# A change to a kernel

A Trainium2 kernel in Tile for eight cores. Each change is traced through the code before it is run; then its result is given, and at the end why.

## The inputs

From the reference program:

~~~python
kernel_name = 'mk_macaron_d1_jaxref_r8_5bdc24'
~~~

The reference program's inputs, by name, type and shape, before any split over the cores:

~~~text
L0_attn_x: bfloat16 [1, 2048, 256]
L0_attn_Wq: bfloat16 [256, 256]
L0_attn_Wk: bfloat16 [256, 256]
L0_attn_Wv: bfloat16 [256, 256]
L0_attn_Wo: bfloat16 [256, 256]
L0_ffn_gate_w: bfloat16 [64, 256]
L0_ffn_w_gate: bfloat16 [64, 96, 256]
L0_ffn_w_up: bfloat16 [64, 96, 256]
L0_ffn_w_down: bfloat16 [64, 256, 96]
~~~

## The kernel

This version passes the check below. Parts that the changes do not touch are left out, as marked.

~~~python
import math
import numpy as np
import concourse.bass as bass
from concourse import mybir
F32 = mybir.dt.float32
BF16 = mybir.dt.bfloat16
AF = mybir.ActivationFunctionType
ALU = mybir.AluOpType
GROUPS = [list(range(8))]
S, D, E, F, H, DK = 2048, 256, 64, 96, 16, 16
NCH, CH, OWN = 4, 512, 64
CAP = 2 * S * 8 // E
QMAX, KMAX = 560.0, 140.0
DEN_LO, DEN_HI = 1e-30, 1e34
# ... lines 15 to 22 left out
def kernel(tc, ins, outs):
    nc = tc.nc
    PSUM = bass.MemoryType.PSUM
# ... lines 26 to 40 left out
    inv = np.exp(-math.log(10000.0) * np.arange(0, DK, 2, dtype=np.float32) / DK).astype(np.float32)
    fr_np = np.arange(S, dtype=np.float32)[:, None] * inv[None, :]
    rope_np = np.concatenate([np.cos(fr_np), -np.sin(fr_np), np.sin(fr_np)], axis=1).astype(np.float32)
    rope_np = np.ascontiguousarray(rope_np.reshape(NCH, 8, OWN, 24))
# ... lines 45 to 52 left out
    from contextlib import ExitStack
    with ExitStack() as es:
        cst = es.enter_context(tc.sbuf_pool(name="cst", bufs=1))
        wk = es.enter_context(tc.sbuf_pool(name="wk", bufs=2))
        ps = es.enter_context(tc.tile_pool(name="ps", bufs=1, space=PSUM))
        def mmtile(shape, dtype=F32, name="mm"):
            return ps.tile(shape, dtype, name=name, tag="mm", bufs=7)
        xpair = cst.tile([128, 2, D], BF16, name="xpair")
# ... lines 61 to 67 left out
        gwn = cst.tile([E, D], BF16, name="gwn")
        nc.scalar.dma_start(out=gwn[:], in_=ins["L0_ffn_gate_w"][:, :])
        wgn = cst.tile([128, 6, D], BF16, name="wgn")
        nc.sync.dma_start(out=wgn[:], in_=ins["L0_ffn_w_gate"].rearrange("e f d -> (e f) d").rearrange("(p j) d -> p j d", j=6))
        wun = cst.tile([128, 6, D], BF16, name="wun")
# ... lines 73 to 77 left out
        sel = seltri[:, 0:512].rearrange("p (c m) -> p c m", c=4)
        tri = seltri[:, 512:640]
        summ = seltri[:, 640:896].rearrange("p (b m) -> p b m", b=4)
        wdn = cst.tile([128, 2, 8, F], BF16, name="wdn")
        for k in range(2):
            nc.sync.dma_start(out=wdn[:, k], in_=ins["L0_ffn_w_down"].rearrange("e (k d) f -> k d e f", k=2)[k])
        wan = cst.tile([128, 4, 2, D], BF16, name="wan")
        rope = cst.tile([OWN, NCH, 24], F32, name="rope")
        xown = cst.tile([OWN, NCH, D], BF16, name="xown")
        def late_loads(after):
# ... lines 88 to 91 left out
            ds.append(nc.sync.dma_start(
                out=xown[:],
                in_=x[0].rearrange("(c r i) d -> i r c d", c=NCH, r=8)[:, bass.ds(pid_sp, 1), :, :].rearrange("i r c d -> i (r c) d"),
            ))
            for t, nm in enumerate(["Wq", "Wk", "Wv", "Wo"]):
                ds.append(nc.sync.dma_start(out=wan[:, t], in_=ins["L0_attn_" + nm].rearrange("(k p) d -> p k d", p=128)))
            for d in ds:
                tc.add_manual_dep(d.ins, after.ins.name, mybir.DependencyInfo(mybir.DependencyClass.Sync, mybir.DependencyReason.DATA), reason="loads behind the first exchange")
# ... lines 100 to 103 left out
        ones = cst.tile([128, CH], BF16, name="ones")
# ... lines 105 to 108 left out
        wdT = cst.tile([128, 6, D], BF16, name="wdT")
        wqkvT = cst.tile([128, 2, 3, D], BF16, name="wqkvT")
        woT = cst.tile([128, 2, D], BF16, name="woT")
        xT = {(st, c): cst.tile([128, 8, 2 * OWN], BF16, name=f"xT{st}_{c}") for st in (1, 3) for c in range(NCH)}
        wr1 = cst.tile([128, 8, OWN], BF16, name="wr1")
        nc.vector.memset(wr1[:], 0.0)
        wr3 = [cst.tile([8, 8, OWN], BF16, name=f"wr3_{c}") for c in range(NCH)]
        yr = {(st, c): cst.tile([128, 4, D], BF16, name=f"yr{st}_{c}") for st in (1, 3) for c in range(NCH)}
        qkvT = [cst.tile([128, 3, 8, OWN], BF16, name=f"qkvT{c}") for c in range(NCH)]
        for c in range(NCH):
            nc.vector.memset(qkvT[c][0:64, 2], 0.0)
        cr = [cst.tile([OWN, 8, 32], BF16, name=f"cr{c}") for c in range(NCH)]
        fr = [cst.tile([OWN, 8, D], BF16, name=f"fr{c}") for c in range(NCH)]
        flags = cst.tile([16, 8, 4], BF16, name="flags")
        okay = cst.tile([128, NCH, 10], BF16, name="okay")
        nc.vector.memset(okay[:], 1.0)
        limit = cst.tile([OWN, 2], F32, name="limit")
        nc.vector.memset(limit[:, 0:1], QMAX)
        nc.vector.memset(limit[:, 1:2], KMAX)
        shared = [t[:] for t in [flags, *xT.values(), wr1, *wr3, *yr.values(), *qkvT, *cr, *fr]]
        V = [cst.tile([128, 4, 2, 17], BF16, name=f"V{c}") for c in range(NCH)]
        for c in range(NCH):
            nc.vector.memset(V[c][:, :, :, 16:17], 1.0)
        x1 = cst.tile([OWN, NCH, D], F32, name="x1")
        x2 = cst.tile([OWN, NCH, D], F32, name="x2")
        cp = [0]
        def evac(o, i):
            cp[0] += 1
            if cp[0] % 2:
                nc.vector.tensor_copy(o, i)
            else:
                nc.scalar.copy(o, i)
        def prep_gate():
            p = mmtile([128, 2, E], BF16, "pgw")
            for k in range(2):
                nc.tensor.transpose(p[:, k, :], gwn[:, k * 128:(k + 1) * 128], identb[:E, :E])
            nc.vector.tensor_copy(gwT[:], p[:])
        def prep_gu(which):
            for j0 in range(0, 6, 2):
                for src, dst in (((wgn, wgT), (wun, wuT))[which],):
                    p = mmtile([128, 2, 2, 128], BF16, "pw")
                    for j in range(2):
                        for k in range(2):
                            nc.tensor.transpose(p[:, j, k, :], src[:, j0 + j, k * 128:(k + 1) * 128], identb[:])
                    nc.scalar.copy(dst[:, j0:j0 + 2], p[:])
        def prep_down():
            for j0 in range(0, 6, 2):
                p = mmtile([128, 2, D], BF16, "pd")
                for j in range(2):
                    for k in range(2):
                        v = wdn[:, k].rearrange("d e (a j) -> d e a j", j=6)[:, :, :, j0 + j]
                        nc.tensor.transpose(p[:, j, k * 128:(k + 1) * 128], v, identb[:])
                nc.vector.tensor_copy(wdT[:, j0:j0 + 2], p[:])
        def prep_attn():
            for t in range(4):
                for k in range(2):
# ... lines 165 to 181 stand in the diff
        cc = fast.enter_context(tc.collective(replica_groups=GROUPS, shared_outs=shared, sems=4 + 1 + 4 + 4 + 8 + 4 + 4 + 4 + 1, stream="all"))
        free = list(cc.sems)
        slow = []
        def send(*legs):
            if slow:
                with tc.collective(replica_groups=GROUPS, shared_outs=[leg[0] for leg in legs], sems=1, stream="slow") as one:
                    (s0,) = one.sems
                    tot = sum(one.remote_dma_broadcast_einops(dst, src, remote_sem=s0, **{kind: pat}) for dst, src, kind, pat in legs)
                    one.wait_inc(s0, tot, acquire=[leg[0] for leg in legs])
                return None
            s0 = free.pop()
            tot = 0
            for dst, src, kind, pat in legs:
                tot += cc.remote_dma_broadcast_einops(dst, src, remote_sem=s0, **{kind: pat})
            return s0, tot
        def recv(s, *dst):
            if s is None:
                return
            cc.wait_inc(s[0], s[1], acquire=list(dst))
        sx, sw, sy, sq, sc_, sf = {}, {}, {}, {}, {}, {}
# ... lines 202 to 207 stand in the diff
        def layernorm(src, dst):
            st = wk.tile([OWN, 6], F32, name="bnst")
# ... lines 210 to 217 stand in the diff
            m8 = wk.tile([128, 2, 8], F32, name="m8")
            nm = wk.tile([128, 2], F32, name="nm")
            ex = wk.tile([128, 2, E], F32, name="ex")
            sm = wk.tile([128, 2], F32, name="sm")
            rp = wk.tile([128, 2, E], F32, name="rp")
            rc = wk.tile([128, 2], F32, name="rc")
            pr = wk.tile([128, 2, E], F32, name="pr")
            wt = wk.tile([128, 2, E], BF16, name="wt")
# ... lines 226 to 236 stand in the diff
            nc.vector.tensor_tensor(wt[:n, :q], pr[:n, :q], mk[:n, :q], op=ALU.mult)
            return wt
        wkp1 = cst.tile([128, CH], BF16, name="wkp1")
        xs1 = cst.tile([128, NCH, 2, OWN], BF16, name="xs1")
        def route1_a():
            st = wk.tile([128, 2, 6], F32, name="bnst2")
            mv = wk.tile([128, 2, 2], F32, name="bnmv2")
            for q in range(2):
# ... lines 245 to 251 stand in the diff
                p = mmtile([128, 2, 128], F32, "pxt")
                for k in range(2):
                    nc.tensor.transpose(p[:, k, :], xn[:, k * 128:(k + 1) * 128], ident[:])
                (nc.scalar.copy, nc.vector.tensor_copy)[q](xs1[:, 2 * q:2 * q + 2], p[:].rearrange("p k (c i) -> p c k i", c=2))
                for c in (2 * q, 2 * q + 1):
                    sx[1, c] = send((xT[1, c][:], xs1[:, c].rearrange("p k i -> p (k i)"), "repeat", "R p f -> S p R f"))
                xf = wk.tile([128, 2, 128], F32, name="xf1")
                last = (nc.vector.tensor_copy, nc.scalar.copy)[q](xf[:], p[:])
                if q == 1:
                    late_loads(last)
                yield xf
        def route1_b(xfs, meanwhile):
            pl = mmtile([128, 2, E], F32, "plg")
# ... lines 265 to 271 stand in the diff
            for q in range(2):
                nc.tensor.transpose(pw[:, q], wt[:, q], identb[:])
            ws = cst.tile([E, NCH, OWN], BF16, name="ws1")
            nc.vector.tensor_copy(ws[:].rearrange("e (q h) i -> e q (h i)", q=2), pw[:])
            sw[1] = send(*[(wr1[32 * c:32 * c + 8], ws[:, c], "rearrange", "R (S e) i -> S e R i") for c in range(NCH)])
        def gate1():
            recv(sw[1], wr1[:])
# ... lines 279 to 285 stand in the diff
            co = wk.tile([128, 1], F32, name="capoff")
            nc.vector.tensor_scalar(out=co[:], in0=pt[:], scalar1=-1.0, scalar2=float(CAP), op0=ALU.mult, op1=ALU.add)
# ... lines 288 to 313 stand in the diff
        def gate3(c):
            recv(sw[3, c], wr3[c][:])
            wrf = wr3[c][:].rearrange("e r i -> e (r i)")
            ind = wk.tile([8, CH], BF16, name="ind3")
            nc.vector.tensor_single_scalar(ind[:], wrf, 0.0, op=ALU.is_gt)
            cs = wk.tile([8, CH], F32, name="cs3")
            nc.vector.tensor_tensor_scan(cs[:], ones[:8], ind[:], initial=(0.0 if c == 0 else cum[c - 1][:, CH - 1:CH]), op0=ALU.mult, op1=ALU.add)
            cum[c] = cs
            wkp = wk.tile([8, CH], BF16, name="wkp3")
# ... lines 323 to 396 stand in the diff
            for b in range(4):
                nc.tensor.matmul(p[:], lhsT=summ[:, b, :], rhs=yr[st, c][:, b, :], start=(b == 0), stop=(b == 3 and not last))
# ... lines 399 to 415 stand in the diff
            pqk = mmtile([OWN, 2 * D], F32, "pqk")
            pv = mmtile([OWN, D], F32, "pv")
            for k in range(2):
# ... lines 419 to 433 stand in the diff
            t2 = wk.tile([OWN, 32, 2, 8], F32, name="t2", bufs=1)
# ... lines 435 to 442 stand in the diff
                fit = wk.tile([OWN, 2], F32, name="fit")
                nc.vector.tensor_tensor(fit[:], top[:], limit[:], op=ALU.is_le)
                gt = wk.tile([OWN, OWN], BF16, name="gate")
                nc.vector.tensor_scalar(out=gt[:], in0=identb[:OWN, :OWN], scalar1=fit[:, 0:1], scalar2=fit[:, 1:2], op0=ALU.mult, op1=ALU.mult)
                nc.vector.tensor_copy(okay[:OWN, c, 8:10], fit[:])
                gate = gt[:]
            yield
# ... lines 450 to 457 stand in the diff
            pvt = mmtile([128, 4, 64], BF16, "pvt")
# ... lines 459 to 539 stand in the diff
                for j in range(2):
                    q = qkvT[c][32 * j:32 * j + 16, 0].rearrange("p r i -> p (r i)").rearrange("p (n b) -> p b n", b=4)[:, b, :]
                    def scores(kc):
                        sp = mmtile([128, CH], F32, "sp")
                        nc.tensor.matmul(sp[:], lhsT=q, rhs=qkvT[kc][32 * j:32 * j + 16, 1].rearrange("p r i -> p (r i)"), start=True, stop=True)
                        if kc < c:
                            return sp
                        t = wk.tile([128, CH], F32, name="th")
                        nc.vector.tensor_copy(t[:], sp[:])
                        nc.gpsimd.affine_select(out=t[:], in_=t[:], pattern=[[-1, CH]], compare_op=ALU.is_ge, fill=-3.0e38, base=b, channel_multiplier=4)
                        return t
                    mx = wk.tile([128, NCH], F32, name="smx")
                    for kc in range(c + 1):
                        nc.vector.tensor_reduce(out=mx[:, kc:kc + 1], in_=scores(kc)[:], op=ALU.max, axis=mybir.AxisListType.X)
                    nm = wk.tile([128, 1], F32, name="snm")
                    nc.vector.tensor_reduce(out=nm[:], in_=mx[:, :c + 1], op=ALU.max, axis=mybir.AxisListType.X)
                    nc.vector.tensor_scalar_mul(nm[:], nm[:], -0.25)
                    for kc in range(c + 1):
                        pe = wk.tile([128, CH], BF16, name="pT", bufs=9)
                        nc.scalar.activation(pe[:], scores(kc)[:], AF.Exp, scale=0.25, bias=nm[:])
                        pp = mmtile([128, 4, 128], BF16, "spp")
                        for kb in range(4):
                            nc.tensor.transpose(pp[:, kb], pe[:, kb * 128:(kb + 1) * 128], identb[:])
                        pt = wk.tile([128, CH], BF16, name="pT", bufs=9)
                        nc.vector.tensor_copy(pt[:], pp[:].rearrange("p k q -> p (k q)"))
                        for kb in range(4):
                            nc.tensor.matmul(o[:, b, j, :], lhsT=pt[:, kb * 128:(kb + 1) * 128], rhs=V[kc][:, kb, j, :],
# ... lines 567 to 596 stand in the diff
            next(ra, None)
            prep_gate()
# ... lines 599 to 647 stand in the diff
~~~

## The check

Each version is built for the chip and then run in the instruction-level simulator with its race detector on. The run must end, and the outputs must be finite and agree with the reference within bounds. A version can fail by a data race, a semaphore race, a deadlock, NaN or inf, wrong values, a read of memory that it has not written, or a refusal by the build. The simulator fills memory that was never written with NaN and refuses most reads of bytes that still belong to an earlier tile. Tile gives a tile its slot at its first write; tiles of one tag take their slots in the order in which the code first writes them, while other ready work may be reordered; a deadlock over slots is found when the kernel is built.

## Change 1, to the kernel above

~~~diff
--- before.py
+++ after.py
@@ -165,17 +165,18 @@
                     p = mmtile([128, D], BF16, "pa")
                     for kk in range(2):
                         nc.tensor.transpose(p[:, kk * 128:(kk + 1) * 128], wan[:, t, kk, k * 128:(k + 1) * 128], identb[:])
+                    yield
+                    put = nc.scalar.copy if k else nc.vector.tensor_copy
                     if t == 3:
-                        evac(woT[:, k], p[:])
-                        yield
-                        continue
-                    o = wqkvT[:, k, t, :].rearrange("p (j s a) -> p j s a", j=2, s=8)
-                    for j in range(2):
-                        if t < 2:
-                            evac(o[:, j].rearrange("p s (o m) -> p s o m", o=2),
-                                 p[:].rearrange("p (s j m o) -> p j s o m", s=8, j=2, o=2)[:, j])
-                        else:
-                            evac(o[:, j], p[:].rearrange("p (s j a) -> p j s a", s=8, j=2)[:, j])
+                        put(woT[:, k], p[:])
+                    else:
+                        o = wqkvT[:, k, t, :].rearrange("p (j s a) -> p j s a", j=2, s=8)
+                        for j in range(2):
+                            if t < 2:
+                                put(o[:, j].rearrange("p s (o m) -> p s o m", o=2),
+                                    p[:].rearrange("p (s j m o) -> p j s o m", s=8, j=2, o=2)[:, j])
+                            else:
+                                put(o[:, j], p[:].rearrange("p (s j a) -> p j s a", s=8, j=2)[:, j])
                     yield
         fast = ExitStack()
         es.enter_context(fast)
@@ -202,6 +203,7 @@
         def rstd(mv, n, m):
             ve = wk.tile([128, 2], F32, name="bnve")
             nc.vector.tensor_scalar_add(ve[:n, :m], mv, EPS)
+            yield
             rs = wk.tile([128, 2], F32, name="bnrs")
             nc.gpsimd.tensor_tensor(rs[:n, :m], ve[:n, :m], mhalf[:n, :m], op=ALU.pow)
             return rs
@@ -210,8 +212,15 @@
             nc.vector.bn_stats(st[:], src)
             mv = wk.tile([OWN, 2], F32, name="bnmv")
             nc.vector.bn_aggr(mv[:], st[:])
-            rs = rstd(mv[:, 1:2], OWN, 1)
+            rs = yield from rstd(mv[:, 1:2], OWN, 1)
+            yield
             nc.vector.tensor_scalar(out=dst, in0=src, scalar1=mv[:, 0:1], scalar2=rs[:OWN, 0:1], op0=ALU.subtract, op1=ALU.mult)
+        def finish(g):
+            while True:
+                try:
+                    next(g)
+                except StopIteration as e:
+                    return e.value
         def topk(pl, n, q):
             lg = wk.tile([128, 2, E], F32, name="lg")
             nc.vector.tensor_copy(lg[:n, :q], pl[:])
@@ -226,11 +235,15 @@
             for a in range(q):
                 nc.vector.max(m8[:n, a], lg[:n, a])
             nc.vector.tensor_scalar_mul(nm[:n, :q], m8[:n, :q, 0], -1.0)
+            yield
             for a in range(q):
                 nc.scalar.activation(ex[:n, a], lg[:n, a], AF.Exp, bias=nm[:n, a:a + 1], accum_out=sm[:n, a:a + 1])
+            yield
+            for a in range(q):
                 nc.vector.match_replace(out=rp[:n, a], in_to_replace=m8[:n, a], in_values=lg[:n, a], imm_value=-3.0e38)
             mk = wk.tile([128, 2, E], F32, name="mk")
             nc.vector.tensor_tensor(mk[:n, :q], lg[:n, :q], rp[:n, :q], op=ALU.is_gt)
+            yield
             nc.vector.reciprocal(rc[:n, :q], sm[:n, :q])
             for a in range(q):
                 nc.vector.tensor_scalar(out=pr[:n, a], in0=ex[:n, a], scalar1=rc[:n, a:a + 1], scalar2=1e-30, op0=ALU.mult, op1=ALU.max)
@@ -245,7 +258,7 @@
                 nc.vector.bn_stats(st[:, q], xpair[:, q])
             for q in range(2):
                 nc.vector.bn_aggr(mv[:, q], st[:, q])
-            rs = rstd(mv[:, :, 1], 128, 2)
+            rs = finish(rstd(mv[:, :, 1], 128, 2))
             for q in range(2):
                 xn = wk.tile([128, D], F32, name="xn")
                 nc.vector.tensor_scalar(out=xn[:], in0=xpair[:, q], scalar1=mv[:, q, 0:1], scalar2=rs[:, q:q + 1], op0=ALU.subtract, op1=ALU.mult)
@@ -265,7 +278,7 @@
             for q in range(2):
                 for k in range(2):
                     nc.tensor.matmul(pl[:, q], lhsT=xfs[q][:, k, :], rhs=gwT[:, k, :], start=(k == 0), stop=(k == 1))
-            wt = topk(pl, 128, 2)
+            wt = finish(topk(pl, 128, 2))
             meanwhile()
             yield
             pw = mmtile([E, 2, 128], BF16, "pwt")
@@ -279,7 +292,7 @@
             wrf = wr1[:].rearrange("e r i -> e (r i)")
             ind = wk.tile([128, CH], BF16, name="ind")
             nc.vector.tensor_single_scalar(ind[:], wrf, 0.0, op=ALU.is_gt)
-            cs = wk.tile([128, CH], F32, name="cs", bufs=1)
+            cs = wk.tile([128, CH], F32, name="th", bufs=2)
             nc.vector.tensor_tensor_scan(cs[:], ones[:], ind[:], initial=0.0, op0=ALU.mult, op1=ALU.add)
             pt = mmtile([128, 1], F32, "ptot")
             nc.tensor.matmul(pt[:], lhsT=low[:], rhs=cs[:, CH - 1:CH], start=True, stop=True)
@@ -288,26 +301,32 @@
             nc.vector.scalar_tensor_tensor(out=wkp1[:], in0=cs[:], scalar=co[:], in1=wrf, op0=ALU.is_le, op1=ALU.mult)
         def route3(c):
             xn = wk.tile([OWN, D], F32, name="xn3")
-            layernorm(x2[:, c, :], xn[:])
+            yield from layernorm(x2[:, c, :], xn[:])
             yield
             p = mmtile([128, 2, OWN], F32, "pxt")
             for k in range(2):
                 nc.tensor.transpose(p[:, k, :], xn[:, k * 128:(k + 1) * 128], ident[:OWN, :OWN])
+            yield
             xs = cst.tile([128, 2 * OWN], BF16, name=f"xs3_{c}")
             nc.scalar.copy(xs[:], p[:].rearrange("p a b -> p (a b)"))
+            yield
+            sx[3, c] = send((xT[3, c][:], xs[:], "repeat", "R p f -> S p R f"))
+            yield
             xf = wk.tile([128, 2, OWN], F32, name="xf")
             nc.vector.tensor_copy(xf[:], p[:])
-            sx[3, c] = send((xT[3, c][:], xs[:], "repeat", "R p f -> S p R f"))
             yield
             pl = mmtile([OWN, 1, E], F32, "plg")
             for k in range(2):
                 nc.tensor.matmul(pl[:, 0], lhsT=xf[:, k, :], rhs=gwT[:, k, :], start=(k == 0), stop=(k == 1))
-            wt = topk(pl, OWN, 1)
+            yield
+            wt = yield from topk(pl, OWN, 1)
             yield
             pw = mmtile([E, OWN], BF16, "pwt")
             nc.tensor.transpose(pw[:], wt[:OWN, 0], identb[:OWN, :OWN])
+            yield
             ws = cst.tile([E, OWN], BF16, name=f"ws3_{c}")
             nc.vector.tensor_copy(ws[:], pw[:])
+            yield
             sw[3, c] = send((wr3[c][:], ws[:], "rearrange", "R (S e) i -> S e R i"))
             yield
         cum = {}
@@ -323,74 +342,76 @@
             nc.vector.scalar_tensor_tensor(out=wkp[:], in0=cs[:], scalar=float(CAP), in1=wrf, op0=ALU.is_le, op1=ALU.mult)
             return wkp
         def moe(st, c, silu, late=0):
-            wkp = [None]
-            def gate():
-                if st == 3 and wkp[0] is None and (3, c) in sw:
-                    wkp[0] = gate3(c)
-            recv(sx[st, c], xT[st, c][:])
-            xt = xT[st, c]
-            hs = []
-            sc = None
-            held = []
+            hs = {}
+            state = {}
             def scores():
-                gate()
+                if st == 3:
+                    state["wkp"] = gate3(c)
+                    yield
                 psc = mmtile([128, CH], F32, "psc")
                 if st == 1:
                     nc.tensor.matmul(psc[:], lhsT=sel[:, c], rhs=wkp1[:], start=True, stop=True)
                 else:
-                    nc.tensor.matmul(psc[:], lhsT=sel[:8, 0], rhs=wkp[0][:], start=True, stop=True)
-                t = wk.tile([128, CH], BF16, name="sc")
-                nc.scalar.activation(t[:], psc[:], AF.Copy, scale=2.0 if silu else 1.0)
-                return t
-            def product(j, a, u):
-                b = wk.tile([128, CH], BF16, name="hb", bufs=3)
-                nc.vector.tensor_tensor(b[:], u[:], sc[:], op=ALU.mult)
-                h = wk.tile([128, CH], BF16, name="h", bufs=9)
-                (nc.vector if j in ((1, 3, 5) if late else (3, 5)) else nc.gpsimd).tensor_tensor(h[:], a[:], b[:], op=ALU.mult)
-                hs.append(h)
-            for j in range(6):
-                if j == late - 1:
-                    gate()
+                    nc.tensor.matmul(psc[:], lhsT=sel[:8, 0], rhs=state["wkp"][:], start=True, stop=True)
+                yield
+                state["sc"] = wk.tile([128, CH], BF16, name="sc", bufs=4)
+                nc.scalar.activation(state["sc"][:], psc[:], AF.Copy, scale=2.0 if silu else 1.0)
+                yield
+            def tile(j):
+                if j == 0:
+                    recv(sx[st, c], xT[st, c][:])
                 pg = mmtile([128, CH], F32, "pg")
                 pu = mmtile([128, CH], F32, "pu")
                 for dst, w in ((pg, wgT), (pu, wuT)):
                     for k in range(2):
-                        nc.tensor.matmul(dst[:], lhsT=w[:, j, k, :], rhs=xt[:, :, k * OWN:(k + 1) * OWN], start=(k == 0), stop=(k == 1))
-                if j == 0 and not late:
-                    sc = scores()
+                        nc.tensor.matmul(dst[:], lhsT=w[:, j, k, :], rhs=xT[st, c][:, :, k * OWN:(k + 1) * OWN], start=(k == 0), stop=(k == 1))
+                yield
                 a = wk.tile([128, CH], BF16, name="ha", bufs=7)
                 if silu:
                     nc.scalar.activation(a[:], pg[:], AF.Silu)
                 else:
                     th = wk.tile([128, CH], F32, name="th", bufs=2)
                     nc.scalar.activation(th[:], pg[:], AF.Tanh, scale=0.5)
+                if j < late:
+                    u = wk.tile([128, CH], BF16, name="hu", bufs=6)
+                    nc.scalar.copy(u[:], pu[:])
+                else:
+                    u = pu
+                yield
+                b = None
+                if j >= late:
+                    b = wk.tile([128, CH], BF16, name="hb", bufs=4)
+                    nc.vector.tensor_tensor(b[:], u[:], state["sc"][:], op=ALU.mult)
+                    yield
+                if not silu:
                     nc.vector.scalar_tensor_tensor(out=a[:], in0=th[:], scalar=1.0, in1=pg[:], op0=ALU.add, op1=ALU.mult)
-                if j < late:
-                    ub = wk.tile([128, CH], BF16, name="hu", bufs=6)
-                    nc.scalar.copy(ub[:], pu[:])
-                    held.append((j, a, ub))
-                    yield
-                    if j == late - 1:
-                        sc = scores()
-                        for one in held:
-                            product(*one)
+                    if j < late:
                         yield
-                else:
-                    product(j, a, pu)
-                    yield
-            ysend = cst.tile([128, 4, D], BF16, name=f"ysend{c}")
-            for q in range(2):
-                yp = mmtile([128, 2, D], F32, "yp")
-                for j in range(6):
-                    hv = hs[j][:].rearrange("p (s a b) -> p b s a", s=8, b=4)
-                    for b in range(2):
-                        nc.tensor.matmul(yp[:, b, :], lhsT=hv[:, 2 * q + b], rhs=wdT[:, j, :],
-                                         start=(j == 0 and b == 0), stop=(j == 5), skip_group_check=True)
-                nc.scalar.copy(ysend[:, 2 * q:2 * q + 2], yp[:])
-                if q == 0:
-                    yield
-            sy[st, c] = send((yr[st, c][:], ysend[:], "rearrange", "R (S a) b d -> S (R a) b d"))
-            yield
+                if b is None:
+                    b = wk.tile([128, CH], BF16, name="hb", bufs=4)
+                    nc.vector.tensor_tensor(b[:], u[:], state["sc"][:], op=ALU.mult)
+                hs[j] = wk.tile([128, CH], BF16, name="h", bufs=9)
+                (nc.vector if j in ((1, 3, 5) if late else (3, 5)) else nc.gpsimd).tensor_tensor(hs[j][:], a[:], b[:], op=ALU.mult)
+                yield
+            def down():
+                ysend = cst.tile([128, 4, D], BF16, name=f"ysend{c}")
+                for q in range(2):
+                    yp = mmtile([128, 2, D], F32, "yp")
+                    for j in range(6):
+                        hv = hs[j][:].rearrange("p (s a b) -> p b s a", s=8, b=4)
+                        for b in range(2):
+                            nc.tensor.matmul(yp[:, b, :], lhsT=hv[:, 2 * q + b], rhs=wdT[:, j, :],
+                                             start=(j == 0 and b == 0), stop=(j == 5), skip_group_check=True)
+                    yield
+                    nc.scalar.copy(ysend[:, 2 * q:2 * q + 2], yp[:])
+                    yield
+                sy[st, c] = send((yr[st, c][:], ysend[:], "rearrange", "R (S a) b d -> S (R a) b d"))
+                yield
+            g, sn, d = ("G", "S", "D") if st == 1 else ("g", "s", "d")
+            out = {f"{g}{c}{j}": tile(j) for j in range(6)}
+            out[f"{sn}{c}"] = scores()
+            out[f"{d}{c}"] = down()
+            return out
         def reduce_y(st, c, last):
             recv(sy[st, c], yr[st, c][:])
             p = mmtile([OWN, D], F32, "pry")
@@ -399,17 +420,19 @@
             return p
         def post1(c):
             xn = wk.tile([OWN, D], BF16, name="xn2")
-            if slow:
-                layernorm(x1[:, c, :], xn[:])
-            else:
+            src = x1[:, c, :]
+            if not slow:
                 p = reduce_y(1, c, True)
                 nc.tensor.matmul(p[:], lhsT=identb[:OWN, :OWN], rhs=xown[:, c, :], start=False, stop=True)
-                layernorm(p[:], xn[:])
+                yield
+                src = p[:]
                 nc.scalar.copy(x1[:, c, :], p[:])
+            yield from layernorm(src, xn[:])
             yield
             p = mmtile([128, 2, OWN], BF16, "pxt2")
             for k in range(2):
                 nc.tensor.transpose(p[:, k, :], xn[:, k * 128:(k + 1) * 128], identb[:OWN, :OWN])
+            yield
             xt = wk.tile([128, 2, OWN], BF16, name="xt2")
             nc.vector.tensor_copy(xt[:], p[:])
             yield
@@ -419,15 +442,12 @@
                 nc.tensor.matmul(pqk[:], lhsT=xt[:, k, :], rhs=wqkvT[:, k, 0:2, :], start=(k == 0), stop=(k == 1))
             for k in range(2):
                 nc.tensor.matmul(pv[:], lhsT=xt[:, k, :], rhs=wqkvT[:, k, 2, :], start=(k == 0), stop=(k == 1))
+            yield
             gate = identb[:OWN, :OWN]
             if not slow:
                 sqr = wk.tile([OWN, 2 * D], BF16, name="sqr", bufs=1)
                 nc.scalar.activation(sqr[:], pqk[:], AF.Square)
-                part = sqr[:].rearrange("p (h a) -> p h a", a=DK)
-                for w in (8, 4, 2, 1):
-                    half = wk.tile([OWN, 2 * H, w], F32, name=f"nrm{w}", bufs=1)
-                    nc.gpsimd.tensor_tensor(half[:], part[:, :, 0:w], part[:, :, w:2 * w], op=ALU.add)
-                    part = half
+            yield
             qb = wk.tile([OWN, 3 * D], BF16, name="qb")
             t1 = wk.tile([OWN, 64, 8], F32, name="t1", bufs=1)
             nc.vector.tensor_tensor(t1[:], pqk[:].rearrange("p (n m) -> p n m", m=8), rope[:, c, 0:8].unsqueeze(1).to_broadcast([OWN, 64, 8]), op=ALU.mult)
@@ -435,8 +455,18 @@
             qv = pqk[:].rearrange("p (n o m) -> p n o m", o=2, m=8)
             for o in range(2):
                 nc.vector.tensor_tensor(t2[:, :, o, :], qv[:, :, 1 - o, :], rope[:, c, 8 + 8 * o:16 + 8 * o].unsqueeze(1).to_broadcast([OWN, 32, 8]), op=ALU.mult)
+            yield
+            if not slow:
+                part = sqr[:].rearrange("p (h a) -> p h a", a=DK)
+                for w in (8, 4, 2, 1):
+                    half = wk.tile([OWN, 2 * H, w], F32, name=f"nrm{w}", bufs=1)
+                    nc.gpsimd.tensor_tensor(half[:], part[:, :, 0:w], part[:, :, w:2 * w], op=ALU.add)
+                    part = half
+            yield
+            nc.scalar.copy(qb[:, 2 * D:], pv[:])
+            yield
             nc.vector.tensor_tensor(qb[:, :2 * D], t1[:].rearrange("p n m -> p (n m)"), t2[:].rearrange("p n o m -> p (n o m)"), op=ALU.add)
-            nc.scalar.copy(qb[:, 2 * D:], pv[:])
+            yield
             if not slow:
                 top = wk.tile([OWN, 2], F32, name="ntop")
                 nc.vector.tensor_reduce(out=top[:], in_=part[:].rearrange("p (t h) a -> p t (h a)", t=2), op=ALU.max, axis=mybir.AxisListType.X)
@@ -450,8 +480,10 @@
             pt = mmtile([128, 6, OWN], F32, "pqt")
             for t in range(6):
                 nc.tensor.matmul(pt[:, t, :], lhsT=qb[:, t * 128:(t + 1) * 128], rhs=gate if t < 4 else identb[:OWN, :OWN], start=True, stop=True)
+            yield
             qs = cst.tile([128, 2, 3, OWN], BF16, name=f"qs{c}")
             nc.vector.tensor_copy(qs[:].rearrange("p j t i -> p t j i"), pt[:].rearrange("p (t j) i -> p t j i", j=2))
+            yield
             sq[c] = send(*[(qkvT[c][32 * g:32 * g + 16], qs[:, g % 2], "rearrange", "R (S a) t i -> S a t R i") for g in range(4)])
             yield
             recv(sq[c], qkvT[c][:])
@@ -459,81 +491,88 @@
             vf = qkvT[c][0:64, 2].rearrange("p r i -> p (r i)")
             for b in range(4):
                 nc.tensor.transpose(pvt[:, b, :], vf[:, b * 128:(b + 1) * 128], identb[:64, :64])
+            yield
             nc.vector.tensor_copy(V[c][:, :, :, 0:16], pvt[:].rearrange("p b (j a) -> p b j a", j=2)[:, :, :, 0:16])
             yield
         def attn(c):
-            o = ps.tile([128, 4, 2, 17], F32, name="ops", tag="acc", bufs=1)
             qf = qkvT[c][:, 0].rearrange("p r i -> p (r i)")
             blocks = [(kc, kb) for kc in range(c + 1) for kb in range(4)]
-            first = [True]
-            def av(unit, final):
-                for i, (kc, kb, lo, pts) in enumerate(unit):
-                    r0 = 0 if lo == 128 else lo // 64
-                    for j in range(2):
-                        pv4 = pts[j][:].rearrange("p (s a b) -> p b s a", s=8, b=4)
-                        for b in range(4):
-                            nc.tensor.matmul(o[16 * r0:, b, j, :], lhsT=pv4[:, b, r0:, :], rhs=V[kc][:, kb, j, :],
-                                             start=first[0], stop=final and i == 1, skip_group_check=True)
-                            first[0] = False
-            prev = None
-            for u in range(0, len(blocks), 2):
-                cur = []
-                for n in range(2):
-                    kc, kb = blocks[u + n]
-                    kf = qkvT[kc][:, 1].rearrange("p r i -> p (r i)")
-                    lo = 128 * kb if kc == c else 0
-                    sps = []
-                    for j in range(2):
-                        g = 2 * n + j
-                        sp = mmtile([128, CH], F32, "sp")
-                        nc.tensor.matmul(sp[:, lo:], lhsT=kf[32 * g:32 * g + 16, kb * 128:(kb + 1) * 128], rhs=qf[32 * g:32 * g + 16, lo:], start=True, stop=True)
-                        sps.append(sp)
-                    cur.append((kc, kb, lo, sps))
-                if prev is not None:
-                    av(prev, False)
-                unit = []
-                for kc, kb, lo, sps in cur:
-                    pts = []
-                    for j in range(2):
-                        pT = wk.tile([128, CH], BF16, name="pT", bufs=9)
-                        nc.scalar.activation(pT[:, lo:], sps[j][:, lo:], AF.Exp, scale=0.25)
+            units = {}
+            def weights():
+                for u in range(2 * (c + 1)):
+                    cur = []
+                    for n in range(2):
+                        kc, kb = blocks[2 * u + n]
+                        kf = qkvT[kc][:, 1].rearrange("p r i -> p (r i)")
+                        lo = 128 * kb if kc == c else 0
+                        sps = []
+                        for j in range(2):
+                            g = 2 * n + j
+                            sp = mmtile([128, CH], F32, "sp")
+                            nc.tensor.matmul(sp[:, lo:], lhsT=kf[32 * g:32 * g + 16, kb * 128:(kb + 1) * 128], rhs=qf[32 * g:32 * g + 16, lo:], start=True, stop=True)
+                            sps.append(sp)
+                        cur.append((kc, kb, lo, sps))
+                    yield
+                    units[u] = []
+                    for kc, kb, lo, sps in cur:
+                        pts = []
+                        for j in range(2):
+                            pT = wk.tile([128, CH], BF16, name="pT", bufs=9)
+                            nc.scalar.activation(pT[:, lo:], sps[j][:, lo:], AF.Exp, scale=0.25)
+                            pts.append(pT)
+                        yield
                         if kc == c:
-                            nc.vector.tensor_tensor(pT[:, lo:lo + 128], pT[:, lo:lo + 128], tri, op=ALU.mult)
-                            if kb == 1:
-                                nc.vector.memset(pT[:, 0:lo], 0.0)
-                        pts.append(pT)
-                    unit.append((kc, kb, lo, pts))
-                prev = unit
-                yield
-            av(prev, True)
-            den = o[:, :, :, 16].rearrange("p b j -> p (b j)")
-            clip = wk.tile([128, 8], F32, name="clip")
-            nc.vector.tensor_scalar(out=clip[:], in0=den, scalar1=DEN_LO, scalar2=DEN_HI, op0=ALU.max, op1=ALU.min)
-            nc.vector.tensor_tensor(okay[:, c, 0:8], clip[:], den, op=ALU.is_equal)
-            attn_out(c, o, clip)
-            yield
+                            for pT in pts:
+                                nc.vector.tensor_tensor(pT[:, lo:lo + 128], pT[:, lo:lo + 128], tri, op=ALU.mult)
+                                if kb == 1:
+                                    nc.vector.memset(pT[:, 0:lo], 0.0)
+                        units[u].append((kc, kb, lo, pts))
+                        if kc == c:
+                            yield
+            def values():
+                o = ps.tile([128, 4, 2, 17], F32, name="ops", tag="acc", bufs=1)
+                for u in range(2 * (c + 1)):
+                    for i, (kc, kb, lo, pts) in enumerate(units[u]):
+                        r0 = 0 if lo == 128 else lo // 64
+                        for j in range(2):
+                            pv4 = pts[j][:].rearrange("p (s a b) -> p b s a", s=8, b=4)
+                            for b in range(4):
+                                nc.tensor.matmul(o[16 * r0:, b, j, :], lhsT=pv4[:, b, r0:, :], rhs=V[kc][:, kb, j, :],
+                                                 start=(u == 0 and i == 0 and j == 0 and b == 0), stop=(u == 2 * c + 1 and i == 1), skip_group_check=True)
+                    yield
+                den = o[:, :, :, 16].rearrange("p b j -> p (b j)")
+                clip = wk.tile([128, 8], F32, name="clip")
+                nc.vector.tensor_scalar(out=clip[:], in0=den, scalar1=DEN_LO, scalar2=DEN_HI, op0=ALU.max, op1=ALU.min)
+                nc.vector.tensor_tensor(okay[:, c, 0:8], clip[:], den, op=ALU.is_equal)
+                yield
+                yield from attn_out(c, o, clip)
+            return weights(), values()
         def attn_out(c, o, den):
             rc = wk.tile([128, 4, 2, 1], F32, name="rcp")
             nc.vector.reciprocal(rc[:].rearrange("p b j a -> p (b j a)"), den[:])
             cs = cst.tile([128, 4, 32], BF16, name=f"cs_{c}")
             nc.vector.tensor_tensor(cs[:].rearrange("p b (j a) -> p (b j) a", j=2), o[:].rearrange("p b j a -> p (b j) a")[:, :, 0:16],
                                     rc[:].rearrange("p b j a -> p (b j) a").to_broadcast([128, 8, 16]), op=ALU.mult)
+            yield
             sc_[c] = send((cr[c][:], cs[:], "rearrange", "R (S a) b d -> S (a b) R d"))
+            yield
         def verdict():
             p = mmtile([16, 40], F32, "pok")
             nc.tensor.matmul(p[:], lhsT=ones[:, 0:16], rhs=okay[:].rearrange("p c n -> p (c n)"), start=True, stop=True)
+            yield
             mine = cst.tile([16, 4], BF16, name="mine")
             nc.vector.tensor_reduce(out=mine[:], in_=p[:].rearrange("p (a b) -> p a b", a=4), op=ALU.min, axis=mybir.AxisListType.X)
-            got = send((flags[:], mine[:], "repeat", "R p f -> S p R f"))
-            yield
-            recv(got, flags[:])
+            yield
+            verdict_sem.append(send((flags[:], mine[:], "repeat", "R p f -> S p R f")))
+            yield
+        def judge():
+            recv(verdict_sem[0], flags[:])
             low_ = cst.tile([1, 1], F32, name="lowest")
             nc.vector.tensor_reduce(out=low_[:], in_=flags[0:1].rearrange("p r f -> p (r f)"), op=ALU.min, axis=mybir.AxisListType.X)
             bad = cst.tile([1, 1], mybir.dt.int32, name="bad")
             nc.vector.tensor_single_scalar(bad[:], low_[:], 127.5, op=ALU.is_lt)
-            redo.append(nc.values_load(bad[:], min_val=0, max_val=1))
-            yield
-        redo = []
+            return nc.values_load(bad[:], min_val=0, max_val=1)
+        verdict_sem = []
         def attn_true_max(c):
             o = ps.tile([128, 4, 2, 17], F32, name="ops", tag="acc", bufs=1)
             for b in range(4):
@@ -567,30 +606,41 @@
                                              start=(b == 0 and j == 0 and kc == 0 and kb == 0), stop=(kc == c and kb == 3), skip_group_check=True)
             den = wk.tile([128, 8], F32, name="clip")
             nc.vector.tensor_copy(den[:], o[:, :, :, 16].rearrange("p b j -> p (b j)"))
-            attn_out(c, o, den)
+            finish(attn_out(c, o, den))
         def post2(c):
             recv(sc_[c], cr[c][:])
             p = mmtile([128, 2, OWN], BF16, "pct")
             cf = cr[c][:].rearrange("p r d -> p (r d)")
             for k in range(2):
                 nc.tensor.transpose(p[:, k, :], cf[:, k * 128:(k + 1) * 128], identb[:OWN, :OWN])
+            yield
             ct = wk.tile([128, 2, OWN], BF16, name="ct")
             nc.vector.tensor_copy(ct[:], p[:])
             yield
             po = mmtile([OWN, D], F32, "po")
             for k in range(2):
                 nc.tensor.matmul(po[:], lhsT=ct[:, k, :], rhs=woT[:, k, :], start=(k == 0), stop=(k == 1))
+            yield
             nc.vector.tensor_tensor(x2[:, c, :], po[:], x1[:, c, :], op=ALU.add)
             yield from route3(c)
         def fin(c):
+            p = reduce_y(3, c, False)
+            yield
             fo = cst.tile([OWN, D], BF16, name=f"fo{c}")
-            p = reduce_y(3, c, False)
             nc.vector.tensor_tensor(fo[:], p[:], x2[:, c, :], op=ALU.add)
+            yield
             sf[c] = send((fr[c][:], fo[:], "repeat", "R p f -> S p R f"))
             recv(sf[c], fr[c][:])
             nc.sync.dma_start(out=out[0, c * CH:(c + 1) * CH, :].rearrange("(r i) d -> i r d", r=8), in_=fr[c][:])
             yield
-        with tc.manual_schedule(engines={mybir.EngineType.PE}):
+        stages = {"W0": prep_attn(), "X0": verdict()}
+        for c in range(NCH):
+            stages.update(moe(1, c, c == 1, 6 if c == 0 else 0))
+            stages.update(moe(3, c, c == 3, 6 if c == 3 else 2))
+            stages[f"P{c}"], stages[f"Q{c}"], stages[f"F{c}"] = post1(c), post2(c), fin(c)
+            stages[f"A{c}"], stages[f"B{c}"] = attn(c)
+        ET = mybir.EngineType
+        with tc.manual_schedule(engines={ET.PE}):
             ra = route1_a()
             xfs = [next(ra)]
             xfs.append(next(ra))
@@ -599,49 +649,49 @@
             prep_gu(0)
             rb = route1_b(xfs, lambda: prep_gu(1))
             next(rb)
-            m = [moe(1, c, c == 1, 6 if c == 0 else 0) for c in range(NCH)]
-            n = [moe(3, c, c == 3, 6 if c == 3 else 2) for c in range(NCH)]
-            next(m[0])
-            next(m[0])
+            def early(*js):
+                for j in js:
+                    for _ in range(3):
+                        next(stages[f"G0{j}"])
+            early(0, 1)
             next(rb, None)
             prep_down()
-            for _ in range(3):
-                next(m[0])
+            early(2, 3, 4)
             gate1()
-            next(m[0])
-            next(m[0])
-            stages = {"W0": prep_attn()}
-            for c in range(NCH):
-                stages[f"G{c}"] = stages[f"D{c}"] = m[c]
-                stages[f"P{c}"], stages[f"A{c}"], stages[f"Q{c}"] = post1(c), attn(c), post2(c)
-                stages[f"g{c}"] = stages[f"d{c}"] = n[c]
-                stages[f"F{c}"] = fin(c)
-            stages["X0"] = verdict()
+            early(5)
+        with tc.manual_schedule(engines={ET.PE, ET.Activation, ET.DVE, ET.Pool}):
             order = (
-                "G1 G1 G1 G1 D0 D0 G1 G1 P0 G2 D1 D1 P0 P0 G2 P1 G2 P0 G2 G2 P1 G2 G3 P0 P1 G3 D2 D2 P1 A0 G3 A0 "
-                "P1 P2 G3 A0 G3 A1 P2 G3 A1 Q0 P2 Q0 D3 A1 P2 D3 Q0 Q0 A1 P3 Q0 P2 g0 A1 P3 g0 A2 P3 Q1 A2 Q1 P3 "
-                "g0 A2 g0 A2 Q1 P3 g0 A2 Q1 g0 A2 g0 Q1 g1 A2 g1 A3 d0 A3 Q2 Q2 g1 A3 g1 A3 g1 A3 g1 A3 g1 A3 Q2 "
-                "d0 A3 Q2 g2 A3 g2 Q2 d1 X0 Q3 Q3 d1 F0 Q3 Q3 g2 X0 g2 Q3 g2 g2 g2 g3 g3 g3 g3 g3 g3 g3 F1 d2 d2 "
-                "d3 d3 F2 F3 "
+                "G10 S2 G10 S0 S2 G11 S0 G00 W0 G01 G11 G12 W0 G02 W0 G12 G13 G03 W0 G04 G05 W0 G13 S1 S1 W0 W0 S3 W0 G10 W0 S3 "
+                "D0 G11 G10 G12 G13 G11 G14 D0 W0 G13 W0 G14 G14 G15 W0 W0 G15 G15 G20 W0 W0 G20 G20 G21 W0 D0 G12 G14 G15 G20 "
+                "G21 G21 G21 G22 D0 D1 G22 G22 D0 G22 G23 D1 P0 G23 G23 G24 P0 D1 G23 G24 P0 P0 G24 P0 G25 D1 P0 G24 P0 G25 G25 "
+                "G25 G30 P0 D1 P0 P0 P0 D2 G30 G30 P1 D2 P0 G31 P1 D2 P0 G31 P1 G30 P1 P0 G31 D2 P1 P1 G32 P0 D2 G31 P1 G32 G32 "
+                "G32 G33 P1 P1 P2 G33 P1 P1 G33 G34 P2 P1 G34 G35 P0 P2 P1 G33 G35 P1 P1 P0 G34 P1 P0 G34 G35 A0 P2 G35 A0 P1 P2 "
+                "P1 D3 A0 A0 P2 A0 A0 D3 A0 P2 A0 A0 A0 B0 P2 A1 P2 P2 P2 A1 B0 D3 A1 B0 P2 P2 A1 B0 D3 A1 P2 B0 D3 B1 P2 A1 A1 "
+                "P2 A1 Q0 Q0 P3 Q0 A1 A1 P2 Q0 B1 P3 Q0 A1 A1 A1 P3 A1 A1 A1 B1 Q0 B1 P3 Q0 P2 A2 B1 Q0 B1 Q0 A2 Q0 B1 P3 Q0 P3 "
+                "A2 A2 Q0 A2 Q1 P3 Q1 A2 Q1 Q0 Q0 B2 Q1 P3 A2 Q0 A2 Q1 B2 Q1 Q0 A2 Q0 P3 P3 Q1 g00 Q1 Q0 P3 Q1 Q1 P3 A2 P3 g00 "
+                "s0 A2 Q1 P3 A2 B2 g01 Q1 P3 Q1 A2 Q1 g01 P3 g00 A2 B2 Q1 s0 A2 A2 Q1 P3 Q1 A2 A2 Q1 s0 A2 P3 B2 g00 A2 A2 A2 "
+                "g02 s1 A3 g02 A3 B2 g01 A3 B2 s1 g01 g03 B2 s1 g02 B2 B3 g03 A3 g03 A3 g02 Q2 g03 A3 g04 Q2 A3 g04 g04 A3 Q2 "
+                "g04 B3 A3 Q2 g05 A3 Q2 g05 g05 A3 B3 Q2 g05 Q2 A3 g10 A3 Q2 Q2 Q2 g10 Q2 A3 B3 Q2 d0 A3 g10 g10 A3 Q2 Q2 A3 Q2 "
+                "B3 Q2 A3 Q2 A3 Q2 A3 B3 s2 g11 d0 d0 g11 A3 A3 g11 A3 A3 g11 d0 A3 s2 d0 B3 A3 A3 A3 s2 g12 B3 g12 g12 g13 B3 "
+                "g12 B3 F0 g13 g13 g14 F0 B3 g13 F0 X0 g14 g15 g14 Q3 X0 g15 Q3 g20 X0 g14 g15 Q3 g20 Q3 g21 g22 g15 g21 Q3 Q3 "
+                "d1 g20 g22 g21 g20 Q3 d1 g21 d1 Q3 g22 Q3 Q3 g22 Q3 d1 g23 Q3 Q3 Q3 g24 g23 d1 g23 Q3 g24 g25 g23 Q3 F1 Q3 g25 "
+                "g24 Q3 g30 g25 g24 g30 g31 s3 g31 g32 g32 g33 g25 s3 F1 g33 g34 F1 s3 d2 g34 g30 g31 g32 g35 d2 d2 g33 g34 g35 "
+                "g35 d2 d3 d2 d3 d3 F2 d3 F2 d3 F2 F3 F3 F3 "
             )
             for name in order.split():
-                if name == "G1":
-                    for _ in range(2):
-                        next(stages["W0"], None)
                 next(stages[name])
             for name, g in stages.items():
                 assert next(g, None) is None, name
+        redo = judge()
         fast.close()
-        def all_of(g):
-            for _ in g:
-                pass
-        with tc.If(redo[0] != 0):
+        with tc.If(redo != 0):
             slow.append(True)
             for c in range(NCH):
-                all_of(post1(c))
+                finish(post1(c))
             for c in range(NCH):
                 attn_true_max(c)
-                all_of(post2(c))
+                finish(post2(c))
             for c in range(NCH):
-                all_of(moe(3, c, False))
-                all_of(fin(c))
+                for g in sorted((g for g in moe(3, c, False).items()), key=lambda kv: "sgd".index(kv[0][0])):
+                    finish(g[1])
+                finish(fin(c))
~~~

### Trace

1. Hunks in order.
   - `prep_attn`: yields between transpose and copy; copies go to ACT for k=1, DVE for k=0.
   - `rstd`, `layernorm`, `topk` become generators; `finish` drains one.
   - `gate1`: `cs` moves to tag "th", bufs 2.
   - `route3`: more yields; its send comes before `xf`.
   - `moe`: split into stages; "sc" gets 4 slots, "hb" 4.
   - `post1`: split; `nrm` on Pool comes later; the `pv` copy comes before the add.
   - `attn`: split into `weights` and `values`.
   - `attn_out`, `verdict`, `judge`, `post2`, `fin`: split.
   - Driver: a new token list, and manual order on PE, ACT, DVE and Pool.

2. Does each token have a step? Yields per stage: W0 8×2=16; S 2, s 3; D 5; P 18; Q 18; F 3; X0 3. `weights` gives 3 per off-diagonal unit and 5 per diagonal unit: 10, 16, 22, 28. `values` gives 2(c+1)+3: 5, 7, 9, 11, since `attn_out` yields twice. Tiles take 4 steps, except g30..g35 (Silu and j < late), which take 3. G00..G05 have 3 of their 4 spent in `early`. Walking the tokens finds W0 16, A0 10, A1 16, A2 22, A3 28, B0 5, B1 7, B2 9, B3 11, Q3 18. No `next` overruns.

3. Are stages issued after their producers? P0's seventh step reads `wqkvT` after W0's sixteenth. S0 runs before G00's product. D0's fifth step (the send) precedes P0's first, which receives `sy[1, 0]`; P1, P2 and P3 likewise follow D1, D2 and D3. A0 starts after P0's step 17, A1 after P1's 17, A2 after P2's 17, A3 after P3's 18. g00 follows Q0's ninth step (the `sx` send), s0 follows Q0's eighteenth, s3 follows Q3's eighteenth. Tile 0, which holds the `recv`, comes before the other tiles of each chunk.

4. Can `values` read a unit not yet filled? B1's first token follows A1 step 5; its third follows A1 step 16. B2's fourth follows A2 step 14, its fifth follows step 19 (unit 4 ends at 17). B3's fifth follows A3 step 17 (unit 4 is filled at 16), its seventh follows step 25 (unit 6 ends at 23), its eighth follows step 28. V chunks are copied before each. The units listed here are complete when read.

5. With four engines in program order, a slot whose release lies later in the order can deadlock. Does "mm" exceed 7 live tiles?
   - Opening: G10 (2), S2 (3), Silu frees one (2), S0 (3), S2 copy (2), G11 (4). G13's first step reaches 6.
   - Middle: A0's four `sp` tiles with pg of G35 and P2's tile make 6. A1's unit 2 block with P2's `pvt` and P3's tile later makes 6.
   - Tightest: A2 step 13 has pg of g00, pg and pu of g01, plus 4 = 7. A2 step 18 has pg of g01, s0's `psc`, P3's `pvt`, plus 4 = 7. A3 step 1 has pg of g01, pg and pu of g02, plus 4 = 7. A3 step 4 has pg of g02, pg and pu of g03, plus 4 = 7. A3 step 13 has Q2's `pxt`, g10's two, plus 4 = 7.
   - s1's first token only runs `gate3`, without PSUM, so it does not make an eighth.
   - End: peaks at 6 with g15, g20, g21 and g22. The count never exceeds 7.

6. "ops", one slot: B0's `cs` read of `o` is its fourth step, and B1 opens after the fifth. B1's sixth precedes B2's first; B2's eighth precedes B3's first. With 7 "mm" tiles this makes 8 banks, the PSUM count the Trainium skill's PSUM page gives.

7. "pT", 9 slots: A0 finishes with 8 live, B0 step 1 drops to 4, A1 step 2 makes 6, B0 step 2 drops to 2. A1 step 15 gives 8, A2 step 6 gives 8, A2 step 12 gives 8. Never 10.

8. "h", 9 slots: six from G0, then G10, G11, G13 make 9; G12's product waits until after D0 step 3, the last reader of the first six. G22's makes 9 with G1's six, and G23's follows D1 step 3. At the end g30, g31, g32 make 9, and g33 follows d2 step 3. "hb": G12, G14, G15, G20 fill exactly 4, then drain. "ha": six held plus G10 is 7, and G00 frees one before G11's. "hu": six for chunk 0 of stage 1, two each for chunks 0, 1 and 2 of stage 3 and six for its chunk 3.

9. "th", two slots: `cs` lies between G04's and G05's tanh and is released by `wkp1` inside `gate1`. Later pairs are G30/G31, G33/G34, then G35 after G33's last step, then g01/g02, g02/g03, g20/g21, g24/g25. Each third tanh follows a `scalar_tensor_tensor` that releases one.

10. Single-slot tags in `post1`: `sqr` lives steps 8–10, `t1`/`t2` 9–12, last `nrm` 10–13. P1's eighth follows P0's tenth; P1's ninth follows P0's twelfth; P1's tenth follows P0's thirteenth. P2 and P3 are spaced the same way. `bnmv` overlaps only for Q0 and P3, two slots. `cs3`: chunk 2 takes chunk 0's slot after `gate3(1)` has read it.

11. Semaphores: 4+1+4+4+8+4+4+4+1 = 34; sends are 8 `sx`, 5 `sw`, 8 `sy`, 4 `sq`, 4 `sc_`, 4 `sf`, 1 verdict = 34. Each `recv` uses the pair of its own send. Every core issues the same order, and each send precedes its wait, so Pool order makes no cycle.

12. Operands: Pool's `h` product reads `a` and `b`, both SBUF; `pu` goes through DVE or ACT first. `nrm` reads `sqr` in SBUF. `post1` copies `p` to `x1` before the normalisation, while `p` stays live until step 4, so values agree. Space changes by −2 KiB for "cs", +1 for "hb", +2 for "sc": +1 KiB net.

13. Redo branch: sorting by "sgd" runs s, then tiles, then d; `state["sc"]` is set before any product, `hs` before `down`. `slow` sends return None, and `recv` returns. `attn_true_max` drains `attn_out`. `judge` runs after X0 sent.

14. Forecast: no fault met. The riskiest place is the PSUM ring at A2 step 13, closed by `weights` copying out two `sp` tiles per step and by the seven live tiles counted there. Remaining risk lies in unprinted lines and slot handling at the boundary of the two schedules.

Verdict before the run: it passes the check (chance of passing: 80 in 100).

### Result

The version passed the check.

## Why change 1 passed

A near version deadlocked:

~~~text
concourse.bass_interp.DeadlockException: Deadlock detected!
Tile sc_559 (needed by I-560, InstActivation from kernel.py::358) is waiting for a slot of tag 'sc' (without tag= or offset=, a tile's tag is its name) of pool 'wk' (bufs=2); all of that tag's slots are held by sc_432, sc_549.
Tile pu_593 (needed by I-596, InstMatmult from kernel.py::367) is waiting for a slot of tag 'mm' of pool 'ps' (bufs=7); all of that tag's slots are held by pg_573, pg_592, pry_563, psc_554, pu_486, pu_533, pu_574.
If the tiles on a line above must be live at the same time, raise bufs= for their tag or give some of them another tag.
[cut]
~~~

From that version to this one (the hunks that bear on the fault; one other is left out):

~~~diff
--- before.py
+++ after.py
@@ -355,5 +355,5 @@
                     nc.tensor.matmul(psc[:], lhsT=sel[:8, 0], rhs=state["wkp"][:], start=True, stop=True)
                 yield
-                state["sc"] = wk.tile([128, CH], BF16, name="sc")
+                state["sc"] = wk.tile([128, CH], BF16, name="sc", bufs=4)
                 nc.scalar.activation(state["sc"][:], psc[:], AF.Copy, scale=2.0 if silu else 1.0)
                 yield
@@ -662,20 +662,20 @@
         with tc.manual_schedule(engines={ET.PE, ET.Activation, ET.DVE, ET.Pool}):
             order = (
-                "W0 S0 W0 S3 S0 W0 S3 G10 G00 G01 W0 G02 G03 W0 G10 G11 W0 G04 G05 W0 G11 G12 W0 D0 G12 W0 D0 D0 W0 W0 D0 G13 W0 "
-                "D0 W0 G13 S1 W0 S1 W0 S2 W0 G10 S2 P0 G11 G10 G14 P0 G11 G12 G14 G15 G13 P0 G14 G15 G20 G12 P0 G13 P0 G20 G14 "
-                "G21 G15 P0 G15 P0 G21 G20 G21 D1 P0 P0 P0 P0 G22 D1 G20 P0 D1 G22 P0 G21 G22 P0 D1 G23 P0 G22 G23 G24 G23 G23 "
-                "G24 G25 P0 D1 G24 G30 G25 G25 G24 P1 G30 G30 P0 P1 G31 P0 P1 G30 G31 G32 G31 P1 G32 G31 P1 G33 P1 G32 G25 P1 "
-                "G33 G32 G34 P1 P1 G34 P1 P1 G33 D2 P1 G33 G35 D2 P1 D2 G35 G34 G35 A0 G34 D2 A0 G35 P1 A0 A0 D2 D3 P1 A0 P1 A0 "
-                "D3 A0 B0 A0 A0 P2 A0 P1 P2 B0 D3 B0 P2 P1 B0 P2 B0 A1 D3 A1 P2 P2 D3 P2 A1 Q0 Q0 A1 P2 P2 A1 B1 P2 P3 A1 Q0 A1 "
-                "P2 P2 P2 P3 A1 B1 P2 Q0 P3 A1 A1 A1 A1 Q0 A1 P2 B1 P3 A1 A1 P2 A1 P3 P3 B1 Q0 P3 B1 B1 B1 P2 P3 P3 Q0 P3 P3 Q0 "
-                "Q1 P2 A2 P3 A2 Q1 Q0 Q0 Q1 P3 Q0 A2 Q1 P3 A2 Q0 Q1 P3 A2 B2 Q1 P3 g00 A2 A2 Q0 Q0 g00 Q0 A2 B2 g00 P3 A2 A2 P3 "
-                "A2 Q0 B2 Q0 Q0 A2 A2 A2 Q1 s0 B2 g01 Q1 Q1 A2 A2 A2 A2 g01 Q1 A2 B2 g01 s0 A2 A2 A2 g02 s0 A3 g00 g01 g02 A3 B2 "
-                "g02 Q1 A3 B2 g02 g03 B2 Q1 B3 g03 A3 g03 B2 Q1 A3 Q1 g04 g03 A3 Q1 A3 g04 g04 A3 B3 g04 Q2 A3 Q1 Q2 Q1 A3 A3 Q1 "
-                "B3 A3 Q2 A3 Q2 A3 B3 s1 Q2 A3 g05 A3 g05 A3 Q2 B3 g05 Q2 A3 g05 s1 g10 Q2 s1 Q2 Q2 A3 A3 B3 Q2 A3 A3 g11 Q2 A3 "
-                "g10 d0 Q2 Q2 g10 g11 A3 Q2 A3 B3 g10 g11 A3 A3 Q2 g12 A3 d0 Q2 g11 Q2 B3 g12 g12 g13 B3 g12 d0 g13 B3 s2 B3 g14 "
-                "d0 d0 X0 g14 g15 g13 g14 Q3 g15 Q3 F0 g13 Q3 F0 s2 Q3 F0 s2 g20 g14 g15 g20 X0 g21 g15 Q3 g20 X0 d1 g21 Q3 g20 "
-                "g21 Q3 d1 g22 g21 Q3 Q3 Q3 d1 g22 g22 g22 Q3 d1 g23 Q3 d1 Q3 Q3 g24 g23 g23 Q3 F1 g24 g23 Q3 g25 F1 Q3 F1 g24 "
-                "g30 g25 Q3 g25 g24 g30 g31 s3 g31 g32 g32 g33 g25 s3 g33 g34 s3 d2 g34 g30 g31 g32 g35 d2 g33 g34 d2 g35 g35 d2 "
-                "d3 d2 d3 d3 F2 d3 F2 d3 F2 F3 F3 F3 "
+                "G10 S2 G10 S0 S2 G11 S0 G00 W0 G01 G11 G12 W0 G02 W0 G12 G13 G03 W0 G04 G05 W0 G13 S1 S1 W0 W0 S3 W0 G10 W0 S3 "
+                "D0 G11 G10 G12 G13 G11 G14 D0 W0 G13 W0 G14 G14 G15 W0 W0 G15 G15 G20 W0 W0 G20 G20 G21 W0 D0 G12 G14 G15 G20 "
+                "G21 G21 G21 G22 D0 D1 G22 G22 D0 G22 G23 D1 P0 G23 G23 G24 P0 D1 G23 G24 P0 P0 G24 P0 G25 D1 P0 G24 P0 G25 G25 "
+                "G25 G30 P0 D1 P0 P0 P0 D2 G30 G30 P1 D2 P0 G31 P1 D2 P0 G31 P1 G30 P1 P0 G31 D2 P1 P1 G32 P0 D2 G31 P1 G32 G32 "
+                "G32 G33 P1 P1 P2 G33 P1 P1 G33 G34 P2 P1 G34 G35 P0 P2 P1 G33 G35 P1 P1 P0 G34 P1 P0 G34 G35 A0 P2 G35 A0 P1 P2 "
+                "P1 D3 A0 A0 P2 A0 A0 D3 A0 P2 A0 A0 A0 B0 P2 A1 P2 P2 P2 A1 B0 D3 A1 B0 P2 P2 A1 B0 D3 A1 P2 B0 D3 B1 P2 A1 A1 "
+                "P2 A1 Q0 Q0 P3 Q0 A1 A1 P2 Q0 B1 P3 Q0 A1 A1 A1 P3 A1 A1 A1 B1 Q0 B1 P3 Q0 P2 A2 B1 Q0 B1 Q0 A2 Q0 B1 P3 Q0 P3 "
+                "A2 A2 Q0 A2 Q1 P3 Q1 A2 Q1 Q0 Q0 B2 Q1 P3 A2 Q0 A2 Q1 B2 Q1 Q0 A2 Q0 P3 P3 Q1 g00 Q1 Q0 P3 Q1 Q1 P3 A2 P3 g00 "
+                "s0 A2 Q1 P3 A2 B2 g01 Q1 P3 Q1 A2 Q1 g01 P3 g00 A2 B2 Q1 s0 A2 A2 Q1 P3 Q1 A2 A2 Q1 s0 A2 P3 B2 g00 A2 A2 A2 "
+                "g02 s1 A3 g02 A3 B2 g01 A3 B2 s1 g01 g03 B2 s1 g02 B2 B3 g03 A3 g03 A3 g02 Q2 g03 A3 g04 Q2 A3 g04 g04 A3 Q2 "
+                "g04 B3 A3 Q2 g05 A3 Q2 g05 g05 A3 B3 Q2 g05 Q2 A3 g10 A3 Q2 Q2 Q2 g10 Q2 A3 B3 Q2 d0 A3 g10 g10 A3 Q2 Q2 A3 Q2 "
+                "B3 Q2 A3 Q2 A3 Q2 A3 B3 s2 g11 d0 d0 g11 A3 A3 g11 A3 A3 g11 d0 A3 s2 d0 B3 A3 A3 A3 s2 g12 B3 g12 g12 g13 B3 "
+                "g12 B3 F0 g13 g13 g14 F0 B3 g13 F0 X0 g14 g15 g14 Q3 X0 g15 Q3 g20 X0 g14 g15 Q3 g20 Q3 g21 g22 g15 g21 Q3 Q3 "
+                "d1 g20 g22 g21 g20 Q3 d1 g21 d1 Q3 g22 Q3 Q3 g22 Q3 d1 g23 Q3 Q3 Q3 g24 g23 d1 g23 Q3 g24 g25 g23 Q3 F1 Q3 g25 "
+                "g24 Q3 g30 g25 g24 g30 g31 s3 g31 g32 g32 g33 g25 s3 F1 g33 g34 F1 s3 d2 g34 g30 g31 g32 g35 d2 d2 g33 g34 g35 "
+                "g35 d2 d3 d2 d3 d3 F2 d3 F2 d3 F2 F3 F3 F3 "
             )
             for name in order.split():
~~~

The near version broke at the "sc" tag. Here `state["sc"] = wk.tile([128, CH], BF16, name="sc", bufs=4)` leaves no "sc" tile waiting for a slot. Each chunk's scale tile stays live from its activation to that chunk's last `hb` product. In the new order S2 and S0 take tiles first. G05 ends chunk 0's use, then S1 and S3 take theirs. Chunks 2, 1 and 3 are therefore live together: three tiles, four slots.

The near version had bufs=2 and the order `S0 W0 S3 S0 W0 S3`, later `S1 W0 S1 W0 S2 W0 G10 S2`. After G05 frees chunk 0's tile, S3's and S1's fill both slots; by the order of the first writes these are sc_432 and sc_549. S2's activation needs sc_559. The releases come only with chunk 3's and chunk 1's later products. ACT is in manual order, so it stops there, and psc_554 is not evacuated. It, the earlier pu_486 and pu_533, pry_563 and the later pg_573, pu_574 and pg_592 fill all seven "mm" slots, so pu_593 waits: the message's second line follows from the first.

The deciding rule comes from the message and the code: a first write waits for a free slot, and a manually ordered engine cannot pass it.

On a chip. No chip run of this version is shown, and a pass in the simulator leaves that open.

The trace in hindsight. The forecast was right. Step 5 has one slip: the four `sp` tiles of A1's unit 2 are copied out (A1 steps 8 and 10) before P2's `pvt` is written, so the six tiles it counts there come with unit 3, at A1 step 12; the bound of 7 stands. Step 9's list of "th" pairs is incomplete: g00/g01, g14/g15, g15/g20, g21/g22 and g23/g24 also hold both slots, but its conclusion that each third tanh follows a release holds. The "mm" counting in step 5 and the "h", "ha" and "hb" counts in step 8 close real risks. However, no step counts live "sc" tiles: step 1 only notes ""sc" gets 4 slots", and step 12 only adds their 2 KiB. The count that decides the near version, three live against two slots, is missing. The pass settles the doubt left in step 14 about slot handling at the boundary of the two schedules. Nothing in the trace rested on a guessed left-out line.

To carry over. When a change puts several engines in manual order and staggers stages, count for every shared tag the tiles live between first write and last reader in that order, small per-chunk tags like "sc" included.
